# A deeper pipeline for the first layer's dense stage: four hidden slots in PSUM and SBUF, with masking and folding moved earlier

A Trainium2 kernel in raw Bass, reviewed for correctness before it was run.

## The reference

~~~python
import numpy as np
import jax
import jax.numpy as jnp
def _softmax(x, axis=-1):
    return jax.nn.softmax(x, axis=axis)
def _gelu(x):
    return jax.nn.gelu(x, approximate=True)
def _silu(x):
    return jax.nn.silu(x)
def _sigmoid(x):
    return jax.nn.sigmoid(x)
def _layernorm(x, axis=-1, eps=1e-05):
    m = jnp.mean(x, axis=axis, keepdims=True)
    v = jnp.var(x, axis=axis, keepdims=True)
    return (x - m) / jnp.sqrt(v + eps)
def _scatter_add(tgt, idx, src, axis=0):
    return tgt.at[idx].add(src)
def _segment_sum(src, seg, n):
    return jax.ops.segment_sum(src, seg, n)
kernel_name = 'mk_adj_resnorm_d2_adj_r2_ba421a'
def setup_inputs(seed: int=0):
    np.random.seed(seed)
    _w = jnp.asarray
    def _rec_inputs():
        import jax
        import jax.numpy as jnp
        _gk = jax.random.key(seed)
        x = -0.0002928 + 1 * jax.random.normal(jax.random.fold_in(_gk, 1), (4096, 256), jnp.float32)
        _a = jax.random.bernoulli(jax.random.fold_in(_gk, 2), 0.00390625, (4096, 4096))
        _a = jnp.logical_or(_a, jnp.swapaxes(_a, -1, -2))
        _a = jnp.logical_or(_a, jnp.eye(4096, dtype=bool))
        _af = _a.astype(jnp.float32)
        adj = _af
        return (x, adj)
    x, adj = _rec_inputs()
    def _L0_gnn_setup():
        import jax, jax.numpy as jnp
        import numpy as np
        N = 4096
        F_IN = 256
        F_OUT = 256
        DENSITY = 0.01
        key = jax.random.key(seed)
        k_x, k_adj, k_w, k_b = jax.random.split(key, 4)
        input_features = jax.random.normal(k_x, (N, F_IN), dtype=jnp.float32)
        adj = (jax.random.uniform(k_adj, (N, N)) < DENSITY).astype(jnp.float32)
        idx = jnp.arange(N)
        adj = adj.at[idx, idx].set(1.0)
        W = jax.random.normal(k_w, (F_IN, F_OUT), dtype=jnp.float32) / np.sqrt(F_IN)
        b = jax.random.normal(k_b, (F_OUT,), dtype=jnp.float32) * 0.01
        return {'input_features': input_features, 'adj': adj, 'W': W, 'b': b}
    _L0_gnn_all = _L0_gnn_setup()
    _L0_gnn_in = {k: v for k, v in _L0_gnn_all.items() if k in ('W', 'b')}
    del _L0_gnn_all
    def _L1_gnn_setup():
        import jax, jax.numpy as jnp
        import numpy as np
        KAPPA = -1.0
        EPS = 1e-10
        N, D_IN, D_OUT = (4096, 256, 256)
        def _artan_k(x):
            sc = np.sqrt(-KAPPA)
            return jnp.arctanh(jnp.clip(sc * x, -1.0 + 1e-07, 1.0 - 1e-07)) / sc
        def _tan_k(x):
            sc = np.sqrt(-KAPPA)
            return jnp.tanh(sc * x) / sc
        def _clamp_abs(x, eps=EPS):
            return jnp.where(x >= 0, 1.0, -1.0) * jnp.maximum(jnp.abs(x), eps)
        def _norm(x):
            return jnp.sqrt(jnp.maximum(jnp.sum(x * x, axis=-1, keepdims=True), EPS * EPS))
        def mobius_matvec(W, x):
            x_norm = _norm(x)
            mx = x @ W
            mx_norm = _norm(mx)
            res = _tan_k(mx_norm / x_norm * _artan_k(x_norm)) * (mx / mx_norm)
            return jnp.where(mx_norm <= EPS, 0.0, res)
        def mobius_scalar_mul(r, x):
            x_norm = _norm(x)
            return _tan_k(r * _artan_k(x_norm)) * (x / x_norm)
        def weighted_midpoint_lincomb(A, X):
            gamma = jnp.maximum(2.0 / (1.0 + KAPPA * jnp.sum(X * X, axis=-1, keepdims=True)), 1e-15)
            denom = _clamp_abs(A @ (gamma - 1.0))
            nom = A @ (gamma * X)
            two_mean = nom / denom
            sq = jnp.sum(two_mean * two_mean, axis=-1, keepdims=True)
            a_mean = two_mean / (1.0 + jnp.sqrt(jnp.maximum(1.0 + KAPPA * sq, EPS)))
            alpha = jnp.sum(A, axis=-1, keepdims=True)
            return mobius_scalar_mul(alpha, a_mean)
        def logmap0(x):
            xn = _norm(x)
            return _artan_k(xn) * x / xn
        def expmap0(u):
            un = _norm(u)
            return _tan_k(un) * u / un
        key = jax.random.key(seed)
        k1, k2, k3 = jax.random.split(key, 3)
        X = jax.random.normal(k1, (N, D_IN), dtype=jnp.float32) * 0.001
        A_hat = jax.random.uniform(k2, (N, N), dtype=jnp.float32) / N
        W = jax.random.normal(k3, (D_IN, D_OUT), dtype=jnp.float32) * 0.01
        return {'X': X, 'A_hat': A_hat, 'W': W}
    _L1_gnn_all = _L1_gnn_setup()
    _L1_gnn_in = {k: v for k, v in _L1_gnn_all.items() if k in ('W',)}
    del _L1_gnn_all
    return {'x': x, 'adj': adj, 'L0_gnn_W': _L0_gnn_in['W'], 'L0_gnn_b': _L0_gnn_in['b'], 'L1_gnn_W': _L1_gnn_in['W']}
def reference(x, adj, L0_gnn_W, L0_gnn_b, L1_gnn_W):
    import jax
    import jax.numpy as jnp
    def _L0_gnn_ref(input_features, adj, W, b):
        import jax, jax.numpy as jnp
        import numpy as np
        N = 4096
        F_IN = 256
        F_OUT = 256
        DENSITY = 0.01
        A = (adj != 0).astype(input_features.dtype)
        hidden = input_features @ W + b
        deg = jnp.sum(A, axis=0)
        return A @ hidden / deg[:, None]
    def _L1_gnn_ref(X, A_hat, W):
        import jax, jax.numpy as jnp
        import numpy as np
        KAPPA = -1.0
        EPS = 1e-10
        N, D_IN, D_OUT = (4096, 256, 256)
        def _artan_k(x):
            sc = np.sqrt(-KAPPA)
            return jnp.arctanh(jnp.clip(sc * x, -1.0 + 1e-07, 1.0 - 1e-07)) / sc
        def _tan_k(x):
            sc = np.sqrt(-KAPPA)
            return jnp.tanh(sc * x) / sc
        def _clamp_abs(x, eps=EPS):
            return jnp.where(x >= 0, 1.0, -1.0) * jnp.maximum(jnp.abs(x), eps)
        def _norm(x):
            return jnp.sqrt(jnp.maximum(jnp.sum(x * x, axis=-1, keepdims=True), EPS * EPS))
        def mobius_matvec(W, x):
            x_norm = _norm(x)
            mx = x @ W
            mx_norm = _norm(mx)
            res = _tan_k(mx_norm / x_norm * _artan_k(x_norm)) * (mx / mx_norm)
            return jnp.where(mx_norm <= EPS, 0.0, res)
        def mobius_scalar_mul(r, x):
            x_norm = _norm(x)
            return _tan_k(r * _artan_k(x_norm)) * (x / x_norm)
        def weighted_midpoint_lincomb(A, X):
            gamma = jnp.maximum(2.0 / (1.0 + KAPPA * jnp.sum(X * X, axis=-1, keepdims=True)), 1e-15)
            denom = _clamp_abs(A @ (gamma - 1.0))
            nom = A @ (gamma * X)
            two_mean = nom / denom
            sq = jnp.sum(two_mean * two_mean, axis=-1, keepdims=True)
            a_mean = two_mean / (1.0 + jnp.sqrt(jnp.maximum(1.0 + KAPPA * sq, EPS)))
            alpha = jnp.sum(A, axis=-1, keepdims=True)
            return mobius_scalar_mul(alpha, a_mean)
        def logmap0(x):
            xn = _norm(x)
            return _artan_k(xn) * x / xn
        def expmap0(u):
            un = _norm(u)
            return _tan_k(un) * u / un
        XW = mobius_matvec(W, X)
        AXW = weighted_midpoint_lincomb(A_hat, XW)
        return expmap0(jax.nn.relu(logmap0(AXW)))
    x = _layernorm(x + _L0_gnn_ref(x, adj, L0_gnn_W, L0_gnn_b), axis=-1)
    x = _layernorm(x + _L1_gnn_ref(x, adj, L1_gnn_W), axis=-1)
    return x
_drawn_inputs = setup_inputs
def setup_inputs(seed=0):
    import zlib
    import numpy as np
    out = dict(_drawn_inputs(seed))
    spreads = {}
    factors = {'L0_gnn_b': 5.965}
    for name, (base, spread) in spreads.items():
        noise = np.random.default_rng([zlib.crc32(name.encode()), seed]).standard_normal(out[name].shape)
        drawn = base * np.exp(spread * noise) if base else spread * noise
        out[name] = jnp.asarray(drawn.astype(out[name].dtype))
    for name, factor in factors.items():
        out[name] = (out[name] * factor).astype(out[name].dtype)
    return out
~~~

## The kernel before

This version passed the check below.

~~~python
from contextlib import ExitStack
import concourse.bass as bass
from concourse import mybir
P = 128
N = 4096
F = 256
T = N // P
PAIRS = T // 2
GT = 8
GROUPS = T // GT
RING = 4
WT = 16
SLOTS = GT // 2
KS = 8
CS = 4
KT = F // P
HALF = N // 2
BITS = 32
G = F + 2
F32 = mybir.dt.float32
F32R = mybir.dt.float32r
BF16 = mybir.dt.bfloat16
I32 = mybir.dt.int32
U8 = mybir.dt.uint8
U16 = mybir.dt.uint16
U32 = mybir.dt.uint32
ALU = mybir.AluOpType
ACT = mybir.ActivationFunctionType
LN_EPS = 1e-5
EPS = 1e-10
ATANH_MAX = 0.99999988079071044921875
SERIES_BELOW = 0.25
SERIES = [1.0 / (2 * n + 1) for n in range(9)]
def adj_resnorm(nc, x, adj, w0, bias, w1, out):
    x_rows = x.rearrange("(k w c) f -> w k (c f)", k=KS, c=CS)
    out_rows = out.rearrange("(k w c) f -> k w (c f)", k=KS, c=CS)
    adj_rows = adj.rearrange("(k w c) j -> k c w j", k=KS, c=CS)
    with ExitStack() as ctx:
        def sb(name, shape, dt):
            return ctx.enter_context(nc.sbuf_tensor(name, shape, dt))
        def psum(name, shape, dt):
            return ctx.enter_context(nc.psum_tensor(name, shape, dt))
        def sem(name):
            return ctx.enter_context(nc.semaphore(name))
        feats = sb("feats", [P, T, 2, G], F32R)
        bits = sb("bits", [P, 2, N], U16)
        nodes = sb("nodes", [P, T, F], F32)
        wide = sb("wide", [P, T * G], F32)
        planes = sb("planes", [P, BITS, 2 * P], U16)
        pass0 = sb("pass0", [P, BITS * 2 * P], U16)
        ones_zeros = sb("ones_zeros", [P, 2, BITS, P], F32R)
        w0_sb = sb("w0_sb", [P, KT, F], F32)
        w1_sb = sb("w1_sb", [P, KT, F], F32)
        bias_sb = sb("bias_sb", [P, F], F32)
        ident = sb("ident", [P, P], F32)
        ones_bf = sb("ones_bf", [P, 1], BF16)
        junk = sb("junk", [P, F], F32)
        junk2 = sb("junk2", [P, F], F32)
        stats = sb("stats", [P, GT, 6], F32)
        moments = sb("moments", [P, GT, 2], F32)
        rows_of = {n: sb(n, [P, T], F32) for n in (
            "inv_deg", "mean", "ratio", "mx_ss", "nom_ss", "u_ss")}
        small = {n: sb(n, [P, T], F32) for n in (
            "half", "neg_half", "rstd", "x_norm", "v0", "v1", "v2", "v3", "arg", "fun", "atanh", "gamma1", "scale",
            "ss", "den", "alpha", "mx_norm", "inv_den", "coef", "length", "warm")}
        spread = sb("spread", [P, GROUPS, 2, GT], F32)
        roots = sb("roots", [P, GROUPS, 2, GT], F32)
        exponents = sb("exponents", [P, 2, GT], F32)
        below = sb("below", [P, T], U32)
        mask = pass0[:, 0:N].bitcast(U8).rearrange("p (b j) -> p b j", b=2)
        mask_words = pass0[:, 0:N].bitcast(I32).rearrange("p (b j) -> p b j", b=2)
        colsum = pass0[:, N:N + N // 2].bitcast(I32)
        colsum_bytes = pass0[:, N:N + N // 2].bitcast(U8)
        fold4 = pass0[:, 6144:7168].bitcast(I32)
        fold2 = pass0[:, 7168:7680].bitcast(I32)
        packed = pass0[:, 7680:8192].bitcast(I32).rearrange("p (b j) -> p b j", b=2)
        packed_f32 = pass0[:, 7680:8192].bitcast(F32).rearrange("p (b j) -> p b j", b=2)
        planes_of = [planes[:, :, :], pass0[:, :].rearrange("p (s i) -> p s i", s=BITS)]
        x_ring = nodes[:, 0:RING * CS, :]
        xT = nodes[:, RING * CS:RING * CS + 2, :]
        hid = nodes[:, RING * CS + 2:RING * CS + 4, :]
        counts = pass0[:, 0:N].bitcast(BF16)
        x1_ring = pass0[:, 0:N].bitcast(F32).rearrange("p (b f) -> p b f", b=GT)
        x1T = pass0[:, 6144:7168].bitcast(F32).rearrange("p (b f) -> p b f", b=2)
        chunks = wide[:, 0:4 * HALF].rearrange("p (q j) -> p q j", q=4)
        x_again = wide[:, 0:T * F].rearrange("p (t f) -> p t f", t=T)
        mx = x_again
        sums = wide[:, :].rearrange("p (t g) -> p t g", t=T)
        p_rows = psum("p_rows", [P, 2, 512], F32)
        p_dense = psum("p_dense", [P, 2, 512], F32)
        p_bits = psum("p_bits", [P, 512], F32)
        p_sums = psum("p_sums", [P, 2, 512], F32)
        p_deg = psum("p_deg", [P, 512], F32)
        w_landed = sem("w_landed")
        x_landed = [sem(f"x_landed{i}") for i in range(RING)]
        xa_landed = [sem(f"xa_landed{i}") for i in range(GROUPS)]
        adj_landed = [sem(f"adj_landed{i}") for i in range(4)]
        const_ready = sem("const_ready")
        x_transposed = sem("x_transposed")
        xT_stored = sem("xT_stored")
        dense_done = sem("dense_done")
        split_step = sem("split_step")
        chunk_masked = sem("chunk_masked")
        fold_step = sem("fold_step")
        packed_ready = sem("packed_ready")
        bytes_counted = sem("bytes_counted")
        bits_transposed = sem("bits_transposed")
        bits_stored = sem("bits_stored")
        unpacked = sem("unpacked")
        converted = sem("converted")
        product_done = sem("product_done")
        sums_stored = sem("sums_stored")
        counts_ready = sem("counts_ready")
        deg_done = sem("deg_done")
        wait_passed = sem("wait_passed")
        x1_ready = sem("x1_ready")
        mx_stored = sem("mx_stored")
        feats_ready = sem("feats_ready")
        nom_ss_done = sem("nom_ss_done")
        hid_ready = sem("hid_ready")
        hi_done = sem("hi_done")
        step = sem("step")
        square_arg = sem("square_arg")
        pow_arg = sem("pow_arg")
        pow_done = sem("pow_done")
        act_arg = sem("act_arg")
        act_done = sem("act_done")
        warmed = sem("warmed")
        u_ss_done = sem("u_ss_done")
        rows_out = sem("rows_out")
        out_stored = sem("out_stored")
        block = ctx.enter_context(nc.Block())
        @block.sync
        def _(sp):
            sp.dma_start(w0_sb[:, :, :], w0.rearrange("(k p) n -> p k n", p=P)).then_inc(w_landed, 16)
            sp.dma_start(bias_sb[:, :], bias.rearrange("(a n) -> a n", a=1).broadcast_to((P, F))).then_inc(w_landed, 16)
            sp.dma_start(w1_sb[:, :, :], w1.rearrange("(k p) n -> p k n", p=P)).then_inc(w_landed, 16)
            with sp.Fori(0, KS) as k:
                for c in range(CS):
                    for h in range(2):
                        q = 2 * (c % 2) + h
                        sp.wait_ge(chunk_masked, 2 * CS * k + 2 * c + h + 1)
                        sp.dma_start(chunks[:, q, :], adj_rows[bass.ds(k, 1), c, :, h * HALF:(h + 1) * HALF])\
                            .then_inc(adj_landed[q], 16)
            for g in range(GROUPS):
                sp.wait_ge(chunk_masked, 4 + 2 * T - GROUPS + g + 1)
                sp.dma_start(x_again[:, GT * g:GT * (g + 1), :].rearrange("p (k c) f -> p k (c f)", c=CS),
                             x_rows[:, GT // CS * g:GT // CS * (g + 1), :]).then_inc(xa_landed[g], 16)
            with sp.Fori(0, GROUPS) as g:
                for h in range(2):
                    k = 2 * g + h
                    sp.wait_ge(rows_out, k + 1)
                    sp.dma_start(out_rows[bass.ds(k, 1), :, :],
                                 nodes[:, bass.ds(CS * k, CS), :].rearrange("p c f -> p (c f)"))\
                        .then_inc(out_stored, 16)
            sp.wait_ge(out_stored, 16 * KS)
        @block.gpsimd
        def _(pool):
            pool.memset(ident[:, :], 0.0).then_inc(const_ready, 1)
            pool.wait_ge(const_ready, 1)
            pool.affine_select(out=ident[:, :], in_=ident[:, :], compare_op=ALU.not_equal, fill=1.0, base=0,
                               pattern=[[-1, P]], channel_multiplier=1).then_inc(const_ready, 1)
            pool.memset(ones_bf[:, :], 1.0).then_inc(const_ready, 1)
            pool.memset(small["half"][:, :], 0.5)
            pool.memset(small["neg_half"][:, :], -0.5)
            pool.memset(exponents[:, 0, :], -0.5)
            pool.memset(exponents[:, 1, :], 0.5)
            pool.memset(colsum, 0)
            pool.memset(feats[:, :, 0, F + 1:G].bitcast(F32), 1.0)
            pool.memset(feats[:, :, 1, F + 1:G].bitcast(F32), 0.0).then_inc(const_ready, 1)
            pool.wait_ge(const_ready, 4)
            pool.sem_inc(bytes_counted, 2)
            with pool.Fori(0, PAIRS) as v:
                for b in range(2):
                    pool.wait_ge(chunk_masked, 4 + 4 * v + 2 * b + 2)
                    pool.wait_ge(bytes_counted, 2 + 2 * v + b)
                    pool.tensor_tensor(colsum, colsum, mask_words[:, b, :], ALU.add)\
                        .then_inc(bytes_counted, 1)
            def power(n, exponent, width):
                pool.wait_ge(pow_arg, n + 1)
                pool.tensor_tensor(small["v1"][:, 0:width], small["v0"][:, 0:width], exponent[:, 0:width], ALU.pow)\
                    .then_inc(pow_done, 1)
            for q in range(GROUPS):
                pool.wait_ge(pow_arg, q + 1)
                pool.tensor_tensor(roots[:, q, :, :], spread[:, q, :, :], exponents[:, :, :], ALU.pow)\
                    .then_inc(pow_done, 1)
            for q in range(T // WT):
                power(GROUPS + q, small["half"], WT)
            with pool.Fori(0, GROUPS) as g:
                power(GROUPS + T // WT + 3 * g, small["half"], 2 * GT)
                power(GROUPS + T // WT + 3 * g + 1, small["half"], GT)
                power(GROUPS + T // WT + 3 * g + 2, small["neg_half"], GT)
        @block.scalar
        def _(act):
            def load_x(k, par):
                act.dma_start(x_ring[:, par * CS:(par + 1) * CS, :].rearrange("p c f -> p (c f)"),
                              x_rows[:, bass.ds(k, 1), :]).then_inc(x_landed[par], 16)
            act.sem_inc(nom_ss_done, 1)
            act.sem_inc(u_ss_done, 1)
            act.sem_inc(warmed, 1)
            act.sem_inc(mx_stored, 4)
            for par in range(RING):
                load_x(par, par)
            def store_xT(n, b, dst=xT):
                act.wait_ge(x_transposed, n + 1)
                act.wait_ge(dense_done, n + 1)
                act.activation(dst[:, b, :], p_rows[:, b, 0:F], ACT.Copy).then_inc(xT_stored, 1)
            def high_part(n, b):
                act.wait_ge(hid_ready, 2 + n + 1)
                act.activation(feats[:, bass.ds(n, 1), 0, 0:F], hid[:, b, :], ACT.Copy).then_inc(hi_done, 1)
            def chunks_of_x(kk, pars, load=True, last=False):
                for par in pars:
                    for c in range(CS):
                        n = CS * (RING * kk + par) + c
                        if not (last and par == RING - 1 and c >= CS - 2):
                            store_xT(n + 2, c % 2)
                        high_part(n, c % 2)
                        if c == CS - 2 and load:
                            act.wait_ge(x_landed[par], 16 * (kk + 1))
                            load_x(RING * (kk + 1) + par, par)
            def convert(v, b, buf=0):
                act.wait_ge(unpacked, v + 1)
                act.wait_ge(product_done, 2 * v + b + 1)
                act.activation(ones_zeros[:, b, :, :], planes_of[buf][:, :, b * P:(b + 1) * P], ACT.Copy)\
                    .then_inc(converted, 1)
            def store_bits(v):
                act.wait_ge(bits_transposed, 2 + 2 * v + 2)
                act.activation(bits[:, :, bass.ds(2 * P * v, 2 * P)],
                               p_bits[:, 0:2 * P].bitcast(U16).rearrange("p (i h) -> p h i", h=2),
                               ACT.Copy).then_inc(bits_stored, 1)
            store_xT(0, 0)
            store_xT(1, 1)
            chunks_of_x(0, range(RING))
            store_bits(0)
            chunks_of_x(1, range(3), load=False)
            convert(0, 0)
            chunks_of_x(1, range(3, RING), load=False, last=True)
            def store_sums(n, dst, src):
                act.wait_ge(product_done, 2 + n + 1)
                act.activation(dst, src, ACT.Copy).then_inc(sums_stored, 1)
            def store0(s, b):
                store_sums(2 * s + b, nodes[:, bass.ds(2 * s + b, 1), :], p_sums[:, b, 0:F])
            def store1(s, b):
                act.wait_ge(product_done, 2 + T + 2 * s + b + 1)
                act.wait_ge(nom_ss_done, 2 * s + b + 1)
                act.activation(junk[:, :], p_sums[:, b, 0:F], ACT.Square,
                               accum_out=rows_of["nom_ss"][:, bass.ds(2 * s + b, 1)]).then_inc(nom_ss_done, 1)
                act.wait_ge(nom_ss_done, 2 * s + b + 2)
                store_sums(T + 2 * s + b, sums[:, bass.ds(2 * s + b, 1), :], p_sums[:, b, 0:G])
            with act.Fori(0, PAIRS - 1) as s:
                convert(s, 1)
                store_bits(s + 1)
                convert(s + 1, 0)
                store0(s, 0)
                store0(s, 1)
            convert(PAIRS - 1, 1)
            store0(PAIRS - 1, 0)
            store0(PAIRS - 1, 1)
            def function(n, which, following, width=GT):
                act.wait_ge(act_arg, n + 1)
                act.activation(small["fun"][:, 0:width], small["arg"][:, 0:width], which).then_inc(act_done, 1)
                act.wait_ge(warmed, n + 1)
                act.activation(small["warm"][:, 0:1], small["half"][:, 0:1], following).then_inc(warmed, 1)
            def rows_of_group(q, served, last=False):
                for i in range(GT):
                    t = GT * q + i
                    b = i % 2
                    if not (last and i == GT - 1):
                        store_xT(T + t + 1, (b + 1) % 2, x1T)
                    act.wait_ge(dense_done, 2 + T + t + 1)
                    act.activation(mx[:, bass.ds(t, 1), :], p_dense[:, b, 0:F], ACT.Copy).then_inc(mx_stored, 1)
                    act.wait_ge(mx_stored, 4 + 2 * t)
                    act.activation(junk[:, :], p_dense[:, b, 0:F], ACT.Square,
                                   accum_out=rows_of["mx_ss"][:, bass.ds(t, 1)]).then_inc(mx_stored, 1)
                    if i in served:
                        function(*served[i])
            store_xT(T, 0, x1T)
            rows_of_group(0, {})
            rows_of_group(1, {})
            rows_of_group(2, {1: (0, ACT.Ln, ACT.Tanh, T)})
            rows_of_group(3, {3: (1, ACT.Tanh, ACT.Tanh, WT)}, last=True)
            convert(PAIRS, 0)
            function(T // WT, ACT.Tanh, ACT.Ln, WT)
            convert(PAIRS, 1)
            def functions(g, piece):
                base = 1 + T // WT + 4 * g
                if piece == 0:
                    function(base, ACT.Ln, ACT.Tanh)
                    function(base + 1, ACT.Tanh, ACT.Ln)
                if piece == 1:
                    function(base + 2, ACT.Ln, ACT.Tanh)
                if piece == 2:
                    act.wait_ge(square_arg, g + 1)
                    for i in range(GT):
                        t = GT * g + i
                        act.wait_ge(u_ss_done, t + 1)
                        act.activation(junk2[:, :], sums[:, bass.ds(t, 1), 0:F], ACT.Square,
                                       accum_out=rows_of["u_ss"][:, bass.ds(t, 1)]).then_inc(u_ss_done, 1)
                    function(base + 3, ACT.Tanh, ACT.Ln)
            def products(g, with_functions=True, first=False, last=False):
                for slot in range(SLOTS):
                    s = SLOTS * g + slot
                    if not (first and slot == 0):
                        convert(PAIRS + s, 1, slot % 2)
                    if with_functions and slot > 0:
                        functions(g - 1, slot - 1)
                    if not (last and slot == SLOTS - 1):
                        convert(PAIRS + s + 1, 0, (slot + 1) % 2)
                    store1(s, 0)
                    store1(s, 1)
            products(0, False, first=True)
            with act.Fori(1, GROUPS - 1) as g:
                products(g)
            products(GROUPS - 1, last=True)
            for piece in range(SLOTS - 1):
                functions(GROUPS - 1, piece)
        @block.tensor
        def _(pe):
            pe.sem_inc(dense_done, 2)
            pe.sem_inc(bits_transposed, 2)
            pe.sem_inc(product_done, 2)
            pe.wait_ge(const_ready, 4)
            pe.wait_ge(w_landed, 48)
            def transpose_rows(rows, b):
                for k in range(KT):
                    last = pe.transpose(p_rows[:, b, k * P:(k + 1) * P], rows[:, k * P:(k + 1) * P], ident[:, :])
                last.then_inc(x_transposed, 1)
            def dense(n, b, rows_T, w):
                pe.wait_ge(xT_stored, n + 1)
                for k in range(KT):
                    last = pe.matmul(p_dense[:, b, 0:F], rows_T[:, b, k * P:(k + 1) * P], w[:, k, :],
                                     start=(k == 0), stop=(k == KT - 1))
                last.then_inc(dense_done, 1)
            def features(kk, last=False):
                for par in range(RING):
                    for c in range(CS):
                        n = CS * (RING * kk + par) + c
                        final = last and par == RING - 1
                        if c == CS - 1 and not final:
                            nxt = (par + 1) % RING
                            pe.wait_ge(x_landed[nxt], 16 * (kk + (2 if nxt == 0 else 1)))
                        if not (final and c == CS - 1):
                            transpose_rows(x_ring[:, (CS * par + c + 1) % (RING * CS), :], (c + 1) % 2)
                        pe.wait_ge(hid_ready, n + 1)
                        dense(n, c % 2, xT, w0_sb)
            def transpose_bits(v):
                pe.wait_ge(packed_ready, 2 * v + 2)
                pe.wait_ge(bits_stored, v + 1)
                for b in range(2):
                    pe.transpose(p_bits[:, b * P:(b + 1) * P], packed_f32[:, b, :], ident[:, :])\
                        .then_inc(bits_transposed, 1)
            pe.wait_ge(x_landed[0], 16)
            transpose_rows(x_ring[:, 0, :], 0)
            features(0)
            transpose_bits(0)
            features(1, last=True)
            def product_part(b, width, tiles):
                for t in tiles:
                    plane = 8 * (t % CS) + t // CS
                    for part in range(2):
                        last = pe.matmul(p_sums[:, b, 0:width], ones_zeros[:, b, plane, :],
                                         feats[:, t, part, 0:width],
                                         start=(t == 0 and part == 0),
                                         stop=(t == T - 1 and part == 1))
                return last
            def product(n, b, width):
                pe.wait_ge(converted, n + 1)
                pe.wait_ge(sums_stored, n + 1)
                product_part(b, width, range(T)).then_inc(product_done, 1)
            pe.wait_ge(split_step, 2 + T)
            with pe.Fori(0, PAIRS - 2) as s:
                transpose_bits(s + 1)
                for b in range(2):
                    product(2 * s + b, b, F)
            transpose_bits(PAIRS - 1)
            product(T - 4, 0, F)
            pe.wait_ge(counts_ready, 1)
            by_tile = counts.rearrange("p (k w c) -> p k w c", k=KS, c=CS)
            for k in range(KS):
                for c in range(CS):
                    last = pe.matmul(p_deg[:, CS * k + c:CS * k + c + 1], by_tile[:, k, :, c], ones_bf[:, :],
                                     start=True, stop=True)
            last.then_inc(deg_done, 1)
            product(T - 3, 1, F)
            product(T - 2, 0, F)
            product(T - 1, 1, F)
            def x1_dense(q, last=False):
                for i in range(GT):
                    t = GT * q + i
                    if not (last and i == GT - 1):
                        pe.wait_ge(x1_ready, t + 2)
                        transpose_rows(x1_ring[:, (i + 1) % GT, :], (i + 1) % 2)
                    pe.wait_ge(mx_stored, 2 * t + 2)
                    dense(T + t, i % 2, x1T, w1_sb)
            pe.wait_ge(x1_ready, 1)
            transpose_rows(x1_ring[:, 0, :], 0)
            with pe.Fori(0, GROUPS - 1) as q:
                x1_dense(q)
            x1_dense(GROUPS - 1, last=True)
            for first, end in ((0, WT), (WT, T - GT), (T - GT, T)):
                for b in range(2):
                    if first == 0:
                        pe.wait_ge(converted, T + b + 1)
                        pe.wait_ge(sums_stored, T + b + 1)
                    pe.wait_ge(feats_ready, end)
                    last = product_part(b, G, range(first, end))
                    if end == T:
                        last.then_inc(product_done, 1)
            with pe.Fori(1, PAIRS) as s:
                for b in range(2):
                    product(T + 2 * s + b, b, G)
        @block.vector
        def _(dve):
            dve.sem_inc(chunk_masked, 4)
            dve.sem_inc(hid_ready, 2)
            dve.sem_inc(split_step, 2)
            dve.sem_inc(bits_stored, 1)
            dve.sem_inc(sums_stored, 2)
            dve.wait_ge(w_landed, 48)
            def split(n, b):
                lo = feats[:, bass.ds(n, 1), 1, 0:F]
                hi = feats[:, bass.ds(n, 1), 0, 0:F]
                dve.wait_ge(hi_done, n + 1)
                dve.tensor_tensor(lo, hid[:, b, :], hi.bitcast(F32), ALU.subtract).then_inc(split_step, 1)
            def hidden(n, b):
                dve.wait_ge(dense_done, 2 + n + 1)
                dve.wait_ge(split_step, n + 1)
                dve.tensor_tensor(hid[:, b, :], p_dense[:, b, 0:F], bias_sb[:, :], ALU.add).then_inc(hid_ready, 1)
            def mask_half(v, b, h):
                if h == 0:
                    dve.wait_ge(bytes_counted, 2 * v + b + 1)
                dve.wait_ge(adj_landed[2 * b + h], 16 * (v + 1))
                dve.tensor_scalar(mask[:, b, h * HALF:(h + 1) * HALF], chunks[:, 2 * b + h, :], 0.0, None,
                                  ALU.not_equal).then_inc(chunk_masked, 1)
            def fold(v, b):
                n = 2 * v + b
                words = mask_words[:, b, :]
                dve.wait_ge(chunk_masked, 4 + 2 * n + 2)
                dve.scalar_tensor_tensor(out=fold4, in0=words[:, 512:1024], scalar=4, in1=words[:, 0:512],
                                         op0=ALU.logical_shift_left, op1=ALU.bitwise_or).then_inc(fold_step, 1)
                dve.wait_ge(fold_step, 2 * n + 1)
                dve.scalar_tensor_tensor(out=fold2, in0=fold4[:, 256:512], scalar=2, in1=fold4[:, 0:256],
                                         op0=ALU.logical_shift_left, op1=ALU.bitwise_or).then_inc(fold_step, 1)
                dve.wait_ge(fold_step, 2 * n + 2)
                dve.wait_ge(bits_transposed, n + 1)
                dve.scalar_tensor_tensor(out=packed[:, b, :], in0=fold2[:, 128:256], scalar=1, in1=fold2[:, 0:128],
                                         op0=ALU.logical_shift_left, op1=ALU.bitwise_or).then_inc(packed_ready, 1)
            def pack(v, b):
                mask_half(v, b, 0)
                mask_half(v, b, 1)
                fold(v, b)
            def unpack(v, rows):
                dve.wait_ge(bits_stored, 1 + v + 1)
                unpack_rows(v, rows)
            def unpack_rows(v, rows, buf=0, ahead=1):
                if not isinstance(v, int) or v > 0:
                    dve.wait_ge(converted, 2 * (v - ahead + 1))
                for h in range(2):
                    for s in range(16):
                        last = dve.tensor_scalar(planes_of[buf][:, 16 * h + s, :], bits[:, h, rows], s, 1,
                                                 ALU.logical_shift_right, ALU.bitwise_and)
                last.then_inc(unpacked, 1)
            hidden(0, 0)
            for n in range(T):
                if n < T - 1:
                    hidden(n + 1, (n + 1) % 2)
                split(n, n % 2)
                v, i = n // (T // 2), n % (T // 2)
                if i % 8 == 2:
                    mask_half(v, i // 8, 0)
                if i % 8 == 4:
                    mask_half(v, i // 8, 1)
                if i % 8 == 6:
                    fold(v, i // 8)
                if n == 20:
                    unpack(0, bass.ds(0, 2 * P))
            with dve.Fori(0, PAIRS - 2) as s:
                pack(s + 2, 0)
                unpack(s + 1, bass.ds(2 * P * (s + 1), 2 * P))
                pack(s + 2, 1)
            dve.wait_ge(bytes_counted, 2 + T)
            dve.tensor_copy(counts, colsum_bytes).then_inc(counts_ready, 1)
            unpack(PAIRS - 1, bass.ds(2 * P * (PAIRS - 1), 2 * P))
            class Steps:
                base, made = 0, 0
            def link(ins):
                Steps.made += 1
                ins.then_inc(step, 1)
                dve.wait_ge(step, Steps.base + Steps.made)
            def settle():
                dve.sem_inc(wait_passed, 1)
            class Asked:
                pow, act = 0, 0
            class Rows:
                width = T
            def sm(n):
                return small[n][:, 0:Rows.width]
            def ts(dst, a, s1, s2, op0, op1=None):
                if op1 is None:
                    link(dve.tensor_scalar(sm(dst), sm(a), s1, None, op0))
                else:
                    link(dve.tensor_scalar(sm(dst), sm(a), s1, s2, op0, op1))
            def tt(dst, a, b, op=ALU.mult):
                link(dve.tensor_tensor(sm(dst), sm(a), sm(b), op))
            def recip(dst, a):
                link(dve.reciprocal(sm(dst), sm(a)))
            def power(meanwhile=lambda: None):
                dve.sem_inc(pow_arg, 1)
                Asked.pow += 1
                meanwhile()
                dve.wait_ge(pow_done, Asked.pow)
                settle()
            def ask_function():
                dve.sem_inc(act_arg, 1)
                Asked.act += 1
            def await_function():
                dve.wait_ge(act_done, Asked.act)
                settle()
            def norm_of(dst, sum_of_squares, meanwhile=lambda: None):
                ts("v0", sum_of_squares, EPS * EPS, None, ALU.max)
                power(meanwhile)
                link(dve.tensor_copy(sm(dst), sm("v1")))
            def norm_from(dst, factor, length):
                tt("v2", factor, length)
                link(dve.scalar_tensor_tensor(out=sm("v2"), in0=sm("v2"), scalar=-1.0, in1=sm("v2"), op0=ALU.mult,
                                              op1=ALU.max))
                ts(dst, "v2", EPS, None, ALU.max)
            def atanh_of(a, meanwhile=lambda: None):
                ts("v1", a, ATANH_MAX, None, ALU.min)
                ts("v2", "v1", -1.0, 1.0, ALU.mult, ALU.add)
                ts("v3", "v1", 1.0, None, ALU.add)
                recip("v2", "v2")
                tt("arg", "v3", "v2")
                ask_function()
                tt("v2", "v1", "v1")
                ts("v3", "v2", SERIES[-1], None, ALU.mult)
                for c in SERIES[-2:0:-1]:
                    link(dve.scalar_tensor_tensor(out=sm("v3"), in0=sm("v3"), scalar=c, in1=sm("v2"), op0=ALU.add,
                                                  op1=ALU.mult))
                link(dve.scalar_tensor_tensor(out=sm("v3"), in0=sm("v3"), scalar=SERIES[0], in1=sm("v1"), op0=ALU.add,
                                              op1=ALU.mult))
                link(dve.tensor_scalar(below[:, 0:Rows.width], sm("v1"), SERIES_BELOW, None, ALU.is_lt))
                meanwhile()
                await_function()
                ts("atanh", "fun", 0.5, None, ALU.mult)
                settle()
                link(dve.copy_predicated(sm("atanh"), below[:, 0:Rows.width], sm("v3")))
            def row(t):
                return nodes[:, bass.ds(t, 1), :].rearrange("p a f -> p (a f)")
            def stats_of(q, residual):
                for i in range(GT):
                    last = residual(GT * q + i)
                link(last)
                settle()
                for i in range(GT):
                    last = dve.bn_stats(stats[:, i, :], row(GT * q + i))
                link(last)
                settle()
                for i in range(GT):
                    last = dve.bn_aggr(moments[:, i, :], stats[:, i, :])
                link(last)
            dve.wait_ge(deg_done, 1)
            link(dve.reciprocal(rows_of["inv_deg"][:, :], p_deg[:, 0:T]))
            def residual0(g):
                dve.wait_ge(xa_landed[g], 16)
                dve.wait_ge(sums_stored, 2 + GT * (g + 1))
                stats_of(g, lambda t: dve.scalar_tensor_tensor(
                    out=row(t), in0=row(t), scalar=rows_of["inv_deg"][:, bass.ds(t, 1)],
                    in1=x_again[:, bass.ds(t, 1), :].rearrange("p a f -> p (a f)"), op0=ALU.mult, op1=ALU.add))
                dve.tensor_scalar(spread[:, g, 1, :], moments[:, :, 1], float(F), 1e-38, ALU.mult,
                                  ALU.max)
                link(dve.tensor_scalar(spread[:, g, 0, :], moments[:, :, 1], LN_EPS, None, ALU.add))
                group = bass.ds(GT * g, GT)
                link(dve.tensor_copy(rows_of["mean"][:, group], moments[:, :, 0]))
                dve.sem_inc(pow_arg, 1)
            def x1_row(t, dst):
                return dve.tensor_scalar(dst, row(t), rows_of["mean"][:, bass.ds(t, 1)],
                                         roots[:, t // GT, 0, t % GT:t % GT + 1], ALU.subtract, ALU.mult)
            def x1_rows(q, half):
                dve.wait_ge(pow_done, q + 1)
                if q > 0:
                    dve.wait_ge(x_transposed, T + GT * (q - 1) + (half + 1) * GT // 2)
                settle()
                for i in range(half * GT // 2, (half + 1) * GT // 2):
                    x1_row(GT * q + i, x1_ring[:, i, :]).then_inc(x1_ready, 1)
            def x1_lengths():
                by_group = small["x_norm"][:, :].rearrange("p (g i) -> p g i", g=GROUPS)
                link(dve.tensor_tensor(by_group, roots[:, :, 1, :], roots[:, :, 0, :], ALU.mult))
                ts("x_norm", "x_norm", EPS, None, ALU.max)
                atanh_of("x_norm", lambda: unpack_rows(PAIRS, bass.ds(0, 2 * P)))
                recip("v1", "x_norm")
                link(dve.tensor_tensor(rows_of["ratio"][:, :], sm("v1"), sm("atanh"), ALU.mult))
            def weigh(q, meanwhile=lambda: None):
                group = bass.ds(WT * q, WT)
                dve.wait_ge(mx_stored, 4 + 2 * WT * (q + 1))
                settle()
                link(dve.tensor_copy(sm("ss"), rows_of["mx_ss"][:, group]))
                norm_of("mx_norm", "ss", meanwhile)
                link(dve.tensor_tensor(sm("arg"), sm("mx_norm"), rows_of["ratio"][:, group], ALU.mult))
                ask_function()
                ts("v2", "mx_norm", EPS, None, ALU.is_gt)
                recip("v1", "mx_norm")
                tt("v2", "v1", "v2")
                await_function()
                tt("v1", "fun", "v2")
                tt("v2", "v1", "v1")
                tt("v2", "v2", "ss")
                ts("v2", "v2", -1.0, 1.0, ALU.mult, ALU.add)
                recip("v2", "v2")
                ts("v2", "v2", 2.0, 1e-15, ALU.mult, ALU.max)
                tt("scale", "v1", "v2")
                for i in range(WT):
                    last = dve.tensor_scalar(feats[:, bass.ds(WT * q + i, 1), 0, 0:F], mx[:, bass.ds(WT * q + i, 1), :],
                                             small["scale"][:, i:i + 1], None, ALU.mult)
                link(last)
                ts("gamma1", "v2", 1.0, None, ALU.subtract)
                link(dve.tensor_scalar(feats[:, group, 0, F], sm("gamma1"), 1.0, None, ALU.mult))
                link(dve.tensor_tensor(feats[:, group, 1, F], sm("gamma1"), feats[:, group, 0, F].bitcast(F32),
                                       ALU.subtract))
            def low_parts(q):
                for i in range(WT):
                    t = WT * q + i
                    dve.scalar_tensor_tensor(
                        out=feats[:, bass.ds(t, 1), 1, 0:F], in0=mx[:, bass.ds(t, 1), :],
                        scalar=small["scale"][:, i:i + 1], in1=feats[:, bass.ds(t, 1), 0, 0:F].bitcast(F32),
                        op0=ALU.mult, op1=ALU.subtract).then_inc(feats_ready, 1)
            def in_loop(body, first, end, steps, powers, functions):
                base, pows, acts = Steps.base + Steps.made, Asked.pow, Asked.act
                with dve.Fori(first, end) as q:
                    Steps.base, Steps.made = base + steps * (q - first), 0
                    Asked.pow, Asked.act = pows + powers * (q - first), acts + functions * (q - first)
                    body(q)
                    assert Steps.made <= steps, Steps.made
                    if Steps.made < steps:
                        dve.sem_inc(step, steps - Steps.made)
                turns = end - first
                Steps.base, Steps.made = base + steps * turns, 0
                Asked.pow, Asked.act = pows + powers * turns, acts + functions * turns
            Rows.width = GT
            residual0(0)
            residual0(1)
            x1_rows(0, 0)
            x1_rows(0, 1)
            residual0(2)
            x1_rows(1, 0)
            x1_rows(1, 1)
            residual0(3)
            x1_rows(2, 0)
            x1_rows(2, 1)
            Asked.pow = GROUPS
            dve.wait_ge(pow_done, GROUPS)
            Rows.width = T
            x1_lengths()
            Rows.width = WT
            def last_x1_rows():
                x1_rows(3, 0)
                x1_rows(3, 1)
            weigh(0, last_x1_rows)
            weigh(1, lambda: low_parts(0))
            low_parts(1)
            Rows.width = GT
            def midpoint(g):
                dve.wait_ge(sums_stored, 2 + T + GT * (g + 1))
                dve.wait_ge(nom_ss_done, 1 + GT * (g + 1))
                settle()
                group = bass.ds(GT * g, GT)
                dve.tensor_copy(sm("ss"), rows_of["nom_ss"][:, group])
                dve.tensor_copy(sm("alpha"), sums[:, group, F + 1])
                link(dve.tensor_copy(sm("den"), sums[:, group, F]))
                ts("v0", "den", 0.0, None, ALU.is_ge)
                ts("v0", "v0", 2.0, -1.0, ALU.mult, ALU.add)
                link(dve.scalar_tensor_tensor(out=sm("v1"), in0=sm("den"), scalar=-1.0, in1=sm("den"), op0=ALU.mult,
                                              op1=ALU.max))
                ts("v1", "v1", EPS, None, ALU.max)
                tt("v1", "v1", "v0")
                recip("inv_den", "v1")
                tt("v2", "inv_den", "inv_den")
                tt("v2", "v2", "ss")
                ts("v2", "v2", -1.0, 1.0, ALU.mult, ALU.add)
                ts("v0", "v2", EPS, None, ALU.max)
                link(dve.tensor_scalar(small["v0"][:, GT:2 * GT], sm("ss"), 1e-38, None, ALU.max))
                power()
                link(dve.tensor_copy(sm("length"), small["v1"][:, GT:2 * GT]))
                ts("v1", "v1", 1.0, None, ALU.add)
                recip("v1", "v1")
                tt("coef", "inv_den", "v1")
                norm_from("x_norm", "coef", "length")
                atanh_of("x_norm")
                tt("arg", "atanh", "alpha")
                ask_function()
                recip("v1", "x_norm")
                tt("coef", "coef", "v1")
                await_function()
                tt("coef", "coef", "fun")
            def rectified(g):
                norm_from("x_norm", "coef", "length")
                atanh_of("x_norm")
                recip("v1", "x_norm")
                tt("v1", "v1", "atanh")
                tt("coef", "coef", "v1")
                for i in range(GT):
                    nom = sums[:, bass.ds(GT * g + i, 1), 0:F]
                    last = dve.tensor_scalar(nom, nom, small["coef"][:, i:i + 1], 0.0, ALU.mult, ALU.max)
                last.then_inc(square_arg, 1)
            def mapped(g):
                dve.wait_ge(u_ss_done, 1 + GT * (g + 1))
                settle()
                link(dve.tensor_copy(sm("v2"), rows_of["u_ss"][:, bass.ds(GT * g, GT)]))
                norm_of("arg", "v2")
                ask_function()
                recip("v2", "arg")
                await_function()
                tt("coef", "fun", "v2")
                stats_of(g, residual_of(g))
                link(dve.tensor_scalar(sm("v0"), moments[:, :, 1], LN_EPS, None, ALU.add))
                power()
                link(dve.tensor_copy(sm("rstd"), sm("v1")))
            def residual_of(g):
                turns = iter(range(GT))
                return lambda t: dve.scalar_tensor_tensor(
                    out=row(t), in0=sums[:, bass.ds(t, 1), 0:F].rearrange("p a f -> p (a f)"),
                    scalar=small["coef"][:, (i := next(turns)):i + 1], in1=row(t), op0=ALU.mult, op1=ALU.add)
            def last_norm(g):
                for i in range(GT):
                    last = dve.tensor_scalar(row(GT * g + i), row(GT * g + i), moments[:, i, 0:1],
                                             small["rstd"][:, i:i + 1], ALU.subtract, ALU.mult)
                    if i % CS == CS - 1:
                        last.then_inc(rows_out, 1)
            pieces = [midpoint, rectified, mapped, last_norm]
            def unpack_for(g, slot):
                s = SLOTS * g + slot + 2
                unpack_rows(PAIRS + s, bass.ds(2 * P * s, 2 * P), slot % 2, 2)
            def group_turn(g, last=False):
                for slot in range(SLOTS):
                    if not (last and slot >= SLOTS - 2):
                        unpack_for(g, slot)
                    pieces[slot](g - 1)
            unpack_rows(PAIRS + 1, bass.ds(2 * P, 2 * P), 1, 2)
            for slot in range(SLOTS):
                unpack_for(0, slot)
                for i in range(GT):
                    last = x1_row(GT * slot + i, row(GT * slot + i))
            link(last)
            in_loop(group_turn, 1, GROUPS - 1, 96, 3, 4)
            group_turn(GROUPS - 1, last=True)
            for piece in pieces:
                piece(GROUPS - 1)
_INS = ["x", "adj", "L0_gnn_W", "L0_gnn_b", "L1_gnn_W"]
def kernel(**inputs):
    import numpy as _np
    import concourse.bacc as _bacc
    from concourse import mybir as _mybir
    from concourse.bass_utils import run_bass_kernel_spmd as _run
    nc = _bacc.Bacc("TRN2", target_bir_lowering=False, num_devices=1, dynamic_dma_scratch_size=512)
    arrays, args = {}, []
    for name in _INS:
        a = _np.ascontiguousarray(inputs[name])
        arrays[f"in_{name}_dram"] = a
        args.append(nc.dram_tensor(f"in_{name}_dram", a.shape, _mybir.dt.from_np(a.dtype), kind="ExternalInput").ap())
    args.append(nc.dram_tensor("out_0_dram", (N, F), F32, kind="ExternalOutput").ap())
    adj_resnorm(nc, *args)
    r = _run(nc, [arrays], core_ids=[0])
    return r.results[0]["out_0_dram"]
~~~

## The change

The first layer's dense products passed through two PSUM slots and two SBUF slots, so TensorE, ScalarE and VectorE often waited for one another. The change introduces `DEEP = 4`: `p_hid` views the two banks of `p_dense` as four 256-column slots, and `hid` grows to four rows of `nodes`. VectorE forms hidden rows three ahead of the split, ScalarE stores transposed rows four ahead of its high parts, and the starting credits rise to match. Masking and folding of the first adjacency chunks move two rows earlier so that the deeper ScalarE order still finds the packed bits in time.

~~~diff
--- before.py
+++ after.py
@@ -8,8 +8,9 @@
 PAIRS = T // 2
 GT = 8
 GROUPS = T // GT
 RING = 4
+DEEP = 4
 WT = 16
 SLOTS = GT // 2
 KS = 8
 CS = 4
@@ -77,9 +78,9 @@
         packed_f32 = pass0[:, 7680:8192].bitcast(F32).rearrange("p (b j) -> p b j", b=2)
         planes_of = [planes[:, :, :], pass0[:, :].rearrange("p (s i) -> p s i", s=BITS)]
         x_ring = nodes[:, 0:RING * CS, :]
         xT = nodes[:, RING * CS:RING * CS + 2, :]
-        hid = nodes[:, RING * CS + 2:RING * CS + 4, :]
+        hid = nodes[:, RING * CS + 2:RING * CS + 2 + DEEP, :]
         counts = pass0[:, 0:N].bitcast(BF16)
         x1_ring = pass0[:, 0:N].bitcast(F32).rearrange("p (b f) -> p b f", b=GT)
         x1T = pass0[:, 6144:7168].bitcast(F32).rearrange("p (b f) -> p b f", b=2)
         chunks = wide[:, 0:4 * HALF].rearrange("p (q j) -> p q j", q=4)
@@ -87,8 +88,9 @@
         mx = x_again
         sums = wide[:, :].rearrange("p (t g) -> p t g", t=T)
         p_rows = psum("p_rows", [P, 2, 512], F32)
         p_dense = psum("p_dense", [P, 2, 512], F32)
+        p_hid = p_dense[:, :, :].rearrange("p b (h f) -> p (b h) f", h=2)
         p_bits = psum("p_bits", [P, 512], F32)
         p_sums = psum("p_sums", [P, 2, 512], F32)
         p_deg = psum("p_deg", [P, 512], F32)
         w_landed = sem("w_landed")
@@ -205,17 +207,17 @@
                 act.wait_ge(x_transposed, n + 1)
                 act.wait_ge(dense_done, n + 1)
                 act.activation(dst[:, b, :], p_rows[:, b, 0:F], ACT.Copy).then_inc(xT_stored, 1)
             def high_part(n, b):
-                act.wait_ge(hid_ready, 2 + n + 1)
+                act.wait_ge(hid_ready, DEEP + n + 1)
                 act.activation(feats[:, bass.ds(n, 1), 0, 0:F], hid[:, b, :], ACT.Copy).then_inc(hi_done, 1)
             def chunks_of_x(kk, pars, load=True, last=False):
                 for par in pars:
                     for c in range(CS):
                         n = CS * (RING * kk + par) + c
-                        if not (last and par == RING - 1 and c >= CS - 2):
-                            store_xT(n + 2, c % 2)
-                        high_part(n, c % 2)
+                        if not (last and par == RING - 1 and c >= CS - DEEP):
+                            store_xT(n + DEEP, c % 2)
+                        high_part(n, c % DEEP)
                         if c == CS - 2 and load:
                             act.wait_ge(x_landed[par], 16 * (kk + 1))
                             load_x(RING * (kk + 1) + par, par)
             def convert(v, b, buf=0):
@@ -227,10 +229,10 @@
                 act.wait_ge(bits_transposed, 2 + 2 * v + 2)
                 act.activation(bits[:, :, bass.ds(2 * P * v, 2 * P)],
                                p_bits[:, 0:2 * P].bitcast(U16).rearrange("p (i h) -> p h i", h=2),
                                ACT.Copy).then_inc(bits_stored, 1)
-            store_xT(0, 0)
-            store_xT(1, 1)
+            for n in range(DEEP):
+                store_xT(n, n % 2)
             chunks_of_x(0, range(RING))
             store_bits(0)
             chunks_of_x(1, range(3), load=False)
             convert(0, 0)
@@ -324,12 +326,12 @@
             def transpose_rows(rows, b):
                 for k in range(KT):
                     last = pe.transpose(p_rows[:, b, k * P:(k + 1) * P], rows[:, k * P:(k + 1) * P], ident[:, :])
                 last.then_inc(x_transposed, 1)
-            def dense(n, b, rows_T, w):
+            def dense(n, b, rows_T, w, dst):
                 pe.wait_ge(xT_stored, n + 1)
                 for k in range(KT):
-                    last = pe.matmul(p_dense[:, b, 0:F], rows_T[:, b, k * P:(k + 1) * P], w[:, k, :],
+                    last = pe.matmul(dst, rows_T[:, b, k * P:(k + 1) * P], w[:, k, :],
                                      start=(k == 0), stop=(k == KT - 1))
                 last.then_inc(dense_done, 1)
             def features(kk, last=False):
                 for par in range(RING):
@@ -341,9 +343,9 @@
                             pe.wait_ge(x_landed[nxt], 16 * (kk + (2 if nxt == 0 else 1)))
                         if not (final and c == CS - 1):
                             transpose_rows(x_ring[:, (CS * par + c + 1) % (RING * CS), :], (c + 1) % 2)
                         pe.wait_ge(hid_ready, n + 1)
-                        dense(n, c % 2, xT, w0_sb)
+                        dense(n, c % 2, xT, w0_sb, p_hid[:, n % DEEP, :])
             def transpose_bits(v):
                 pe.wait_ge(packed_ready, 2 * v + 2)
                 pe.wait_ge(bits_stored, v + 1)
                 for b in range(2):
@@ -366,9 +368,9 @@
             def product(n, b, width):
                 pe.wait_ge(converted, n + 1)
                 pe.wait_ge(sums_stored, n + 1)
                 product_part(b, width, range(T)).then_inc(product_done, 1)
-            pe.wait_ge(split_step, 2 + T)
+            pe.wait_ge(split_step, DEEP + T)
             with pe.Fori(0, PAIRS - 2) as s:
                 transpose_bits(s + 1)
                 for b in range(2):
                     product(2 * s + b, b, F)
@@ -390,9 +392,9 @@
                     if not (last and i == GT - 1):
                         pe.wait_ge(x1_ready, t + 2)
                         transpose_rows(x1_ring[:, (i + 1) % GT, :], (i + 1) % 2)
                     pe.wait_ge(mx_stored, 2 * t + 2)
-                    dense(T + t, i % 2, x1T, w1_sb)
+                    dense(T + t, i % 2, x1T, w1_sb, p_dense[:, i % 2, 0:F])
             pe.wait_ge(x1_ready, 1)
             transpose_rows(x1_ring[:, 0, :], 0)
             with pe.Fori(0, GROUPS - 1) as q:
                 x1_dense(q)
@@ -411,10 +413,10 @@
                     product(T + 2 * s + b, b, G)
         @block.vector
         def _(dve):
             dve.sem_inc(chunk_masked, 4)
-            dve.sem_inc(hid_ready, 2)
-            dve.sem_inc(split_step, 2)
+            dve.sem_inc(hid_ready, DEEP)
+            dve.sem_inc(split_step, DEEP)
             dve.sem_inc(bits_stored, 1)
             dve.sem_inc(sums_stored, 2)
             dve.wait_ge(w_landed, 48)
             def split(n, b):
@@ -424,9 +426,9 @@
                 dve.tensor_tensor(lo, hid[:, b, :], hi.bitcast(F32), ALU.subtract).then_inc(split_step, 1)
             def hidden(n, b):
                 dve.wait_ge(dense_done, 2 + n + 1)
                 dve.wait_ge(split_step, n + 1)
-                dve.tensor_tensor(hid[:, b, :], p_dense[:, b, 0:F], bias_sb[:, :], ALU.add).then_inc(hid_ready, 1)
+                dve.tensor_tensor(hid[:, b, :], p_hid[:, b, :], bias_sb[:, :], ALU.add).then_inc(hid_ready, 1)
             def mask_half(v, b, h):
                 if h == 0:
                     dve.wait_ge(bytes_counted, 2 * v + b + 1)
                 dve.wait_ge(adj_landed[2 * b + h], 16 * (v + 1))
@@ -459,19 +461,20 @@
                     for s in range(16):
                         last = dve.tensor_scalar(planes_of[buf][:, 16 * h + s, :], bits[:, h, rows], s, 1,
                                                  ALU.logical_shift_right, ALU.bitwise_and)
                 last.then_inc(unpacked, 1)
-            hidden(0, 0)
+            for n in range(DEEP - 1):
+                hidden(n, n)
             for n in range(T):
-                if n < T - 1:
-                    hidden(n + 1, (n + 1) % 2)
-                split(n, n % 2)
+                if n + DEEP - 1 < T:
+                    hidden(n + DEEP - 1, (n + DEEP - 1) % DEEP)
+                split(n, n % DEEP)
                 v, i = n // (T // 2), n % (T // 2)
+                if i % 8 == 0:
+                    mask_half(v, i // 8, 0)
                 if i % 8 == 2:
-                    mask_half(v, i // 8, 0)
+                    mask_half(v, i // 8, 1)
                 if i % 8 == 4:
-                    mask_half(v, i // 8, 1)
-                if i % 8 == 6:
                     fold(v, i // 8)
                 if n == 20:
                     unpack(0, bass.ds(0, 2 * P))
             with dve.Fori(0, PAIRS - 2) as s:
~~~

## The check

The check is the build for the chip, then a run in the instruction-level simulator with its race detector on. The run must end, and the outputs must be finite and agree with the reference within bounds. The ways it can end:

A. it passes
B. a data race: two accesses to the same memory (SBUF, PSUM or DRAM) that nothing orders, a PSUM bank conflict among them
C. a semaphore race: a wait that different increments can meet, or an increment or clear that is not ordered with a wait and can change what the wait sees
D. deadlock or hang: instructions wait on each other for ever, whether the build finds the cycle, the simulator stops, or the run times out
E. NaN or inf turns up in an output or on the way
F. wrong values: finite, but they differ from the reference by more than the check allows
G. a read of memory that was never written or still holds another tile's data, or an access out of bounds
H. the build refuses the kernel: no space, an operand or instruction that the hardware rules do not allow, or a check of the builder such as low-precision accumulation
I. the chip stops the program with an error

## The review, before the run

**Semaphore counts.** `hid_ready` and `split_step` start at 4.
- `dense(n)` waits `hid_ready >= n + 1`, so `hidden(n-4)`, the last reader of slot `n % 4`, is done.
- `hidden(n)` waits `split_step >= n + 1`, so `split(n-4)` is done. That split waited on `hi_done`, so both readers of the `hid` slot have finished.
- `high_part` waits `DEEP + n + 1`, which means `hidden(n)`.
- TensorE leaves the phase on `split_step >= DEEP + T`, that is, all 32 splits.

Each count is right for its own 256 columns.

**xT and p_rows.** These stay two deep. `store_xT(n)` waits `dense_done >= n + 1`, which means `dense(n-2)`. The transpose of row n+1 follows `dense(n-1)`, which waited for `store_xT(n-1)`. The prologue stores rows 0..3 and the loop stores rows 4..31. The last chunk skips all four (`c >= CS - DEEP`), so 32 stores in all. Safe.

**x_ring reload.** At `c == CS - 2`, `store_xT(n + 4)` has already required `x_transposed >= n + 5`, so the slot is fully read. Safe.

**Deadlock.** The tight place is the boundary between `features(0)` and `features(1)`.
- `high_part(13)` now sits behind `store_xT(17)`. That store needs row 17 transposed, which comes after `transpose_bits(0)` and needs `packed_ready >= 2`.
- The second fold now runs at n = 12. It needs only `hidden(15)` and `split(12)`.
- `high_part(12)` follows `store_xT(16)`, and row 16 is transposed inside `features(0)`. The cycle is open. At its old place, n = 14, the fold would have closed it.
- `unpack(0)` at n = 20 follows `split(20)`, whose high part comes after `store_bits(0)`. Safe.
- `convert(0, 0)` comes after `high_part(27)`, well past n = 20. Safe.

**SBUF aliasing.** `hid` is `nodes[18:22]`, beside `xT` at 16..17, and within 32 rows. `store0` overwrites these rows only after products that follow the `split_step` wait. Safe.

**Second layer.** `p_dense[:, i % 2, 0:F]` is written after all splits, hence after every `hidden` read. Safe.

**PSUM banks: the place that deserves the least trust.** `p_dense` is `[P, 2, 512]` F32, so each `b` is one 2 KiB bank. `"p b (h f) -> p (b h) f"` puts slots 0 and 1 in bank 0 and slots 2 and 3 in bank 1. The old code gave each slot a whole bank, so waiting for the slot was also waiting for the bank. The new waits guard slots only.

Take n = 1:
- `hidden(0)` on VectorE starts at `dense_done >= 3` and reads columns 0..255 of bank 0.
- `dense(1)` on TensorE writes columns 256..511 of bank 0. It waits `hid_ready >= 2`, already met by the initial 4, and `xT_stored >= 2`.
- `store_xT(1)` waits for row 1's transpose and `dense_done >= 2`, the starting credit. Neither involves `hidden(0)`.

Nothing orders the VectorE read and the TensorE write, and both cover all 128 partitions. The pattern repeats for every odd n. For even n, `dense(n)` is unordered with `hidden(n-3)`, which reads the other half of the same bank. ScalarE supplies no hidden edge: `store_xT(n)` follows only `high_part(n-5)`.

The Trainium skill's PSUM page says two engines on one bank and quadrant at once collide even at disjoint columns, so PSUM must be guarded by bank. Disjoint halves do not help.

**has_written.** `start` on slot 1 clears the bank's bits, but slot 0's two-matmul group has already finished in TensorE order and its data stays. No wrong sum comes from that.

**Shapes and numerics.** The rearrange merges contiguous dimensions, and each 256-column output fits one bank. The arithmetic is unchanged.

Chances: A 7%, B 84%, C 1%, D 3%, E 1%, F 1%, G 1%, H 1%, I 1%.

Forecast: B

## The result

The version failed with a data race.

~~~text
PsumBankConflict: PSUM bank conflict (core 0): DVE READ(p_dense) and the earlier PE WRITE(p_dense) both use PSUM bank 2, partitions 0-31, and nothing orders them: the earlier instruction is PE instruction #10 and engine DVE is only synchronized with PE instructions through #6. Two engines may not access one 2048-byte PSUM bank within the same 32-partition quadrant at the same time, reads included and whether or not their bytes overlap (here partitions 0-127 on PE and 0-127 on DVE): the bank is one single-ported RAM per partition and the hardware does not arbitrate. On trn2 the NEFF runs to completion and NRT reports TRAINIUM_NC_ERROR_TYPE_PSUM_COLLISION (NRT_EXEC_COMPLETED_WITH_ERR, code 1004), a colliding read can return corrupted data and a colliding Activation or DVE write is mostly dropped; measured for every pairing of a PE write, an Activation read or write and a DVE read or write in one block, clean across quadrants and across banks. Order the two with a semaphore wait, or put them on different banks. (neuron-cc's scheduler fences such pairs, in a pass concourse does not run; Tile serializes the accesses to each PSUM bank.)
Prior Instruction I-1363 :  PE Matmult out=[dt.float32@p_dense_set+256:[[1024, 128], [1, 256]]] in=[dt.float32@w0_sb_set+256:[[512, 128], [1, 256]], dt.float32@nodes_set+4480:[[8192, 128], [1, 128]]] start_tensor_calc=False stop_tensor_calc=True tile_size=(128, 128) tile_position=(0, 0)  update:S[dense_done]++1
Current Instruction I-2492 : DVE TensorTensor wait:S[split_step]>=1 out=[dt.float32@nodes_set+4608:[[8192, 128], [1, 256]]] in=[dt.float32@p_dense_set:[[1024, 128], [1, 256]], dt.float32@bias_sb_set:[[256, 128], [1, 256]]] op=AluOpType.add  update:S[hid_ready]++1
~~~

## The repair

A later version passed the same check. Against the failing version:

~~~diff
--- before.py
+++ after.py
@@ -88,10 +88,11 @@
         mx = x_again
         sums = wide[:, :].rearrange("p (t g) -> p t g", t=T)
         p_rows = psum("p_rows", [P, 2, 512], F32)
-        p_dense = psum("p_dense", [P, 2, 512], F32)
-        p_hid = p_dense[:, :, :].rearrange("p b (h f) -> p (b h) f", h=2)
+        p_four = psum("p_four", [P, DEEP, 512], F32)
+        p_hid = p_four[:, :, 0:F]
+        p_dense = p_four[:, 0:2, :]
+        p_sums = p_four[:, 2:4, :]
         p_bits = psum("p_bits", [P, 512], F32)
-        p_sums = psum("p_sums", [P, 2, 512], F32)
         p_deg = psum("p_deg", [P, 512], F32)
         w_landed = sem("w_landed")
         x_landed = [sem(f"x_landed{i}") for i in range(RING)]
~~~

## Why

The fault is this line, together with the raised credits:

`p_hid = p_dense[:, :, :].rearrange("p b (h f) -> p (b h) f", h=2)`

`p_dense` is `[P, 2, 512]` F32, and 512 fp32 values are 2048 bytes, one PSUM bank. The view therefore puts two 256-column slots in each bank: slots 0 and 1 in the first, slots 2 and 3 in the second. With `dve.sem_inc(hid_ready, DEEP)` the wait before `dense(n)`, `pe.wait_ge(hid_ready, n + 1)`, means that `hidden(n-4)` is done. That clears the slot being written. It says nothing about the other slot of the same bank.

The message can be decoded from the code.

- The VectorE instruction waits on `split_step >= 1`, reads `p_dense` at offset 0 and writes `nodes` at 4608 = 18 × 256, which is `hid` slot 0. It is `hidden(0)`.
- The TensorE write is at `p_dense+256`, slot 1. Its operands are `w0_sb+256` and `nodes+4480` = 17 × 256 + 128, so it is the second matmul of a dense call with `xT` slot 1.
- Counting only TensorE's transposes and matmuls from one: row 0's transposes are 1–2, row 1's 3–4, `dense(0)` 5–6, row 2's transposes 7–8, `dense(1)` 9–10. That fits both numbers printed, #10 and #6.
- `hidden(0)` waits for `dense_done >= 3`. The counter starts at 2, so this reaches the end of `dense(0)`, #6, and no further.
- `dense(1)` waits for `hid_ready >= 2`, met by the starting 4, and for `xT_stored >= 2`. `store_xT(1)` does not depend on `hidden(0)`.

So the read of columns 0–255 and the write of columns 256–511 of one bank are unordered on all 128 partitions. PSUM bank 2 fits `p_rows` taking banks 0 and 1.

Before the change, slot 1 was a bank of its own, so the slot wait was also a bank wait.

The repair allocates `p_four = psum("p_four", [P, DEEP, 512], F32)` and sets `p_hid = p_four[:, :, 0:F]`. Each slot now begins a bank of its own. No semaphore changes. The existing waits become sufficient: `dense(n)` waits for `hidden(n-4)`, the last reader of that bank, and `hidden(n)` waits for `dense(n)`. This cures the fault; it does not merely quiet the checker.

The other lines make room. `p_rows`, `p_dense`, `p_bits`, `p_sums` and `p_deg` already took 2 + 2 + 1 + 2 + 1 = 8 banks, so `p_dense` and `p_sums` become views of `p_four`.

Lending the `p_sums` banks is safe by code. The first product comes after `pe.wait_ge(split_step, DEEP + T)`, hence after every split and every `hidden` read. ScalarE reads `p_sums` only after `product_done`. The second layer keeps `p_dense` and `p_sums` on separate banks. No line of the repair is unrelated.

The run stopped at the first conflict. The code has the same gap later, for example `dense(4)` against `hidden(1)`, but no run shows that pair. The message establishes a missing order; it does not show that the two accesses would overlap in time on hardware.

## On a chip

Yes, if the two accesses overlap in time: the Trainium skill's PSUM page reports that a TensorE write and a VectorE read on one bank and quadrant collide even at disjoint columns, end with status 1004 and can return wrong data to the reader. This kernel was not run on a chip, so whether these particular instructions would overlap there is not shown.

## The review in hindsight

The review named the pair that the tool reported, `hidden(0)` against `dense(1)`, and chose the right letter.

The deciding step was the sentence "The new waits guard slots only." It came from turning the rearranged view into bytes: `[P, 2, 512]` F32 means one bank per `b`, so two slots share a bank. The review then put real values into the waits. `hid_ready >= 2` was already met by the starting 4, and `xT_stored >= 2` was traced back through `store_xT(1)` without finding an edge from `hidden(0)`.

It also tested the other possible source of order, ScalarE, and found that `store_xT(n)` follows only `high_part(n-5)`. Each semaphore count looked correct for its own columns, so checking counts per slot alone would have ended in a pass.

The run stopped at the first conflict, so the review's claim about even n was not tested by it. As worded it is too broad: `dense(16)` and `dense(18)` come after `transpose_bits(0)`, whose `packed_ready` wait is met by the fold at n = 12, after `hidden(15)`, so those two are ordered.

## What to carry to other kernels

When a pipeline is deepened by cutting a PSUM buffer into smaller slots, work out the bank of each slot in bytes, and check every wait against the bank and not the slot. A credit that frees a slot is enough only if no other slot of that bank, on the same 32-partition quadrants, can still be in use by another engine. Disjoint columns of one bank do not help. If all eight banks are taken, look for a buffer that is idle in that phase, and confirm that a wait separates the two uses.
